# A change to a kernel

A Trainium2 kernel in raw Bass. Each change is traced through the code before it is run; then its result is given, and at the end why.

## The inputs

From the reference program:

~~~python
kernel_name = 'mk_conv_preact_d2_conv_nchw32_a29c12'
~~~

The reference program's inputs, by name, type and shape:

~~~text
x: float32 [16, 32, 256, 256]
L0_conv_w_c1: float32 [8, 32]
L0_conv_w_c2: float32 [128, 8]
L0_conv_weight1: float32 [4, 32, 32, 3, 3]
L0_conv_weight2: float32 [4, 32, 32, 3, 3]
L0_conv_weight3: float32 [4, 32, 32, 3, 3]
L1_conv_weight: float32 [32, 32, 64, 64]
L1_conv_bias: float32 [32, 1, 1]
~~~

## The kernel

This version passes the check below. Parts that the changes do not touch are left out, as marked.

~~~python
import numpy as np
import concourse.bass as bass
from concourse import mybir
from contextlib import ExitStack
P = 128
C = 32
IMG = 256
W2 = IMG + 2
E = 4
TAPS = 9
Q = 4
CHUNK = 2
NCH = 33
SLOTS = 3
# ... lines 15 to 20 left out
def constants():
    c4 = np.arange(P) // 4
    cq = np.arange(P) % C
# ... lines 24 to 26 left out
    ident = np.eye(P)
    q = np.arange(P) // C
    masks = np.zeros((P, 8))
# ... lines 30 to 34 left out
    return np.concatenate([same_group, to_group, to_channel, ident, groupq, masks], axis=1).astype(np.float32)
NCONST = 5 * P + 8
def build_convs(nc, x, w_c1, w_c2, w1, w2, w3, consts, x1d, stats1_d, S):
# ... lines 38 to 40 left out
    with ExitStack() as ctx:
        sb = lambda n, s, d=f32: ctx.enter_context(nc.sbuf_tensor(n, s, d))
        ps = lambda n, s, d=f32: ctx.enter_context(nc.psum_tensor(n, s, d))
        sem = lambda n: ctx.enter_context(nc.semaphore(n))
# ... lines 45 to 50 left out
        res = {k: sb(f"res_{k}", [P, n, IMG]) for k, n in (("C", 2), ("A", 6), ("B", 6), ("D", 4))}
        out = {k: sb(f"out_{k}", [P, n, IMG]) for k, n in (("C", 2), ("A", 6), ("B", 6), ("D", 4))}
        ring = [{k: sb(f"ring{n}_{k}", [P, 2, SLOTS * CHUNK, W2], f16) for k in "AB"} for n in range(3)]
# ... lines 54 to 93 left out
        bank = [[ps(f"bank{n}{i}", [P, 512]) for i in range(2)] for n in range(3)]
        prep_ps = ps("prep_ps", [P, 512])
        prep_ps2 = ps("prep_ps2", [P, 512])
        first_in = [sem(f"first{i}_in") for i in range(4)]
        loaded, sq_done, mx_done, sc_done, tr_done, ex_done, zeroed, dch, pch, ach, tiny, res_zeroed, rings_zeroed, passed = (
            sem(n) for n in ("loaded", "sq_done", "mx_done", "sc_done", "tr_done", "ex_done", "zeroed",
                             "dch", "pch", "ach", "tiny", "res_zeroed", "rings_zeroed", "passed"))
        x_here = {k: sem(f"x_here_{k}") for k in "CAB"}
        st_here = {k: sem(f"st_here_{k}") for k in "AB"}
        res_here = {k: sem(f"res_here_{k}") for k in "CABD"}
        stored = {k: sem(f"stored_{k}") for k in "CABD"}
        hi_ready = [sem(f"hi{n}_ready") for n in range(3)]
        lo_ready = [sem(f"lo{n}_ready") for n in range(3)]
        b_ready = [sem(f"b{n}_ready") for n in range(3)]
        conv_done = [sem(f"conv{n}_done") for n in range(3)]
        x1_ready, x1_stat, stat_read, bn1_aggr = (sem(n) for n in ("x1_ready", "x1_stat", "stat_read", "bn1_aggr"))
        w_mixed = [sem(f"w{n}_mixed") for n in range(3)]
        w_ready = [sem(f"w{n}_ready") for n in range(3)]
        mean_ready, gm_ready, e_ready, stq_ps, stq_ready, gap_ready, hid_ps, hid_ready, log_ps, lg_ready, exp_ready, \
            coeff_ready, stored_stats = (
                sem(n) for n in ("mean_ready", "gm_ready", "e_ready", "stq_ps", "stq_ready", "gap_ready", "hid_ps",
                                 "hid_ready", "log_ps", "lg_ready", "exp_ready", "coeff_ready", "stored_stats"))
        block = ctx.enter_context(nc.Block())
        def rows(t, s, r0, n):
            return t[s, :, bass.ds(r0, n, 4) if not isinstance(r0, int) else slice(r0, r0 + 4 * (n - 1) + 1, 4), :]
        @block.sync
        def _(sp):
# ... lines 121 to 163 left out
            with sp.Fori(0, S) as s:
                nxt = sp.snap((s + 1) % S)
                n0 = sp.snap(s * NCH)
                with sp.Fori(0, 3) as i:
# ... lines 168 to 193 left out
                sp.sem_inc(passed, 1)
                for g, buf, done in ((1, "A", 9), (2, "B", 10)):
                    sp.wait_ge(x1_ready, n0 + (3 * done + 1) + 1)
                    store_out(buf, s, 6 * done - 4)
# ... lines 198 to 216 left out
        def copy_b(engine, n, slot):
# ... lines 218 to 220 left out
            engine(v(b, 1, s0, 2), v(a, 0, s0, 2))
            if slot:
                return engine(v(b, 0, s0, 2), v(a, 1, s0 - 1, 2))
            engine(v(b, 0, 0, 1), v(a, 1, SLOTS * CHUNK - 1, 1))
            return engine(v(b, 0, 1, 1), v(a, 1, 0, 1))
# ... lines 226 to 231 left out
        @block.tensor
        def _(pe):
            pe.wait_ge(loaded, 6 * 16)
            pe.wait_ge(zeroed, 1)
            for k in range(18):
# ... lines 237 to 239 left out
                dst = (prep_ps, prep_ps2)[k % 2]
                nc.tensor.matmul(dst[:, 0:P], taps_view(m, n, dx), ident, start=True, stop=True).then_inc(tr_done, 1)
# ... lines 242 to 259 left out
            def conv(n, t, slot, count, first):
                pe.wait_ge(b_ready[n], count + (1 + CREDIT))
                emptied = x1_ready if n == 2 else lo_ready[n + 1]
                pe.wait_ge(emptied, (count if first else count - 1) + 1)
                r, s0, dst = ring[n], slot * CHUNK, bank[n][t % 2]
# ... lines 265 to 267 left out
                for dx in range(3):
                    for kind, w in terms:
                        for half, side in ((0, "B"), (1, "A")):
                            last = nc.tensor.matmul(dst[64 * half:64 * half + 64, 0:nb * IMG], w_now[n][:, w, 64 * dx:64 * dx + 64],
# ... lines 272 to 275 left out
            def step(n0, t, after=(None, None, None), weights=None):
                for n in range(3):
                    m = (t - n) % NCH
                    if m == 0 and t >= n:
                        pe.wait_ge(w_ready[n], weights)
# ... lines 281 to 288 left out
            step(0, 0, weights=2)
            step(0, 1, weights=2)
            with pe.Fori(0, S) as s:
                n0 = pe.snap(s * NCH)
                k1 = pe.snap(s + 1)
                step(n0, 2, weights=k1 + 1)
                with pe.Fori(0, 4) as i:
# ... lines 296 to 301 left out
                for t in range(30, NCH + 2):
                    step(n0, t, weights=k1 + 2)
        @block.scalar
        def _(act):
# ... lines 306 to 316 left out
            def b_ring(n, slot, count):
                act.wait_ge(lo_ready[n], count + 1 + 1)
                act.wait_ge(conv_done[n], count - 2 + CREDIT)
                copy_b(nc.scalar.copy, n, slot).then_inc(b_ready[n], 1)
            def hi(n, t, edges, count):
                act.wait_ge(conv_done[n - 1], count + (1 + CREDIT))
                act.wait_ge(conv_done[n], count - 2 + CREDIT)
                slot, src = t % SLOTS, bank[n - 1][t % 2]
                base = 1.0 / WSCALE if n == 1 else 1.0 / (WSCALE * HALF)
                for b, k, sc in spans(n, edges, base):
                    dst = ring[n]["A"][:, 0, slot * CHUNK + b:slot * CHUNK + b + k, 1:1 + IMG]
                    if sc is None:
                        last = nc.scalar.copy(dst, zero.unsqueeze(2).to_broadcast([P, 1, IMG]))
                        continue
                    last = nc.scalar.activation(dst, src[:, b * IMG:(b + k) * IMG].rearrange("p (b w) -> p b w", b=k),
# ... lines 332 to 343 left out
            with act.Fori(0, S) as s:
                n0 = act.snap(s * NCH)
                step(n0, 2)
                with act.Fori(0, 4) as i:
# ... lines 348 to 354 left out
        @block.vector
        def _(dve):
# ... lines 357 to 371 left out
            for n in range(3):
                for counter in (conv_done[n], b_ready[n]):
                    dve.sem_inc(counter, CREDIT)
                dve.sem_inc(lo_ready[n], 1)
                dve.sem_inc(w_ready[n], 1)
            for counter in (x1_ready, x1_stat, *stored.values()):
                dve.sem_inc(counter, 1)
# ... lines 379 to 389 left out
            for k in range(18):
# ... lines 391 to 394 left out
                src = (prep_ps, prep_ps2)[k % 2]
                nc.vector.tensor_scalar(ex[n][:, :, 2 * dx + m, :], src[:, 0:P].rearrange("p (e o) -> p e o", e=E),
# ... lines 397 to 413 left out
            def take_mean(k, nb):
                dve.sem_inc(passed, 1)
# ... lines 416 to 450 left out
            def lo(n, t, edges, count):
                dve.wait_ge(hi_ready[n], count + 1)
                dve.wait_ge(conv_done[n], count - 2 + CREDIT)
                slot, src = t % SLOTS, bank[n - 1][t % 2]
                base = 1.0 / WSCALE if n == 1 else 1.0 / (WSCALE * HALF)
                for b, k, sc in spans(n, edges, base):
# ... lines 457 to 460 left out
                    last = nc.vector.scalar_tensor_tensor(at(1), src[:, b * IMG:(b + k) * IMG].rearrange("p (b w) -> p b w", b=k),
                                                          sc, at(0), ALU.mult, ALU.subtract)
                last.then_inc(lo_ready[n], 1)
            def x1(t, buf, at_block, uses, bn_slot, count):
# ... lines 465 to 469 left out
                dst = out[buf][:, at_block:at_block + nb, :]
                nc.vector.scalar_tensor_tensor(dst, bank[2][t % 2][:, 0:nb * IMG].rearrange("p (b w) -> p b w", b=nb),
# ... lines 472 to 482 left out
            def step(n0, t, x1_args=None, edges=False, extra=None):
                m, up, down = (k % NCH for k in (t, t + 1, t - 1))
                lo(1, m, m if edges else None, n0 + t)
# ... lines 486 to 488 left out
                if t:
                    lo(2, down, down if edges else None, n0 + (t - 1))
# ... lines 491 to 509 left out
            with dve.Fori(0, S) as s:
# ... lines 511 to 515 left out
                with dve.Fori(0, 4) as i:
# ... lines 517 to 530 left out
                k2 = dve.snap(s + 2)
                for t in range(27, NCH + 2):
                    buf, first_t = ("A", 27) if t < 30 else ("B", 30) if t < 33 else ("D", 33)
                    u = None if t != first_t else s if buf == "D" else s * 5 + 4
                    extra = {27: (take_dev, k1, nb), 29: (take_hidden, k1, nb), 30: (take_coeff, k1, nb),
                             NCH - 1: (install, 0, n0 + NCH, k2), NCH: (install, 1, n0 + NCH, k2)}.get(t)
# ... lines 537 to 541 left out
                install(2, n0 + NCH, k2)
                dve.wait_ge(x1_stat, n0 + NCH + 1)
                dve.sem_inc(passed, 1)
# ... lines 545 to 548 left out
        @block.gpsimd
        def _(pool):
# ... lines 551 to 559 left out
            def norms_of(k, pb):
                pool.wait_ge(stq_ready, k + 1)
                pool.sem_inc(passed, 1)
# ... lines 563 to 568 left out
                pool.sem_inc(passed, 1)
            pk = [0]
            def link(ins, before):
# ... lines 572 to 574 left out
                pool.sem_inc(passed, 1)
            def weights(n, k, pb):
# ... lines 577 to 583 left out
                pool.sem_inc(passed, 1)
            def normalise(t, buf, at_block, here, count, pb):
                if here is not None:
                    pool.wait_ge(x_here[buf], here)
# ... lines 588 to 590 left out
                pool.sem_inc(passed, 1)
                s0 = (t % SLOTS) * CHUNK
                hi, lo = (ring[0]["A"][:, k, s0:s0 + CHUNK, 1:1 + IMG] for k in range(2))
# ... lines 594 to 597 left out
                src = x_in[buf][:, at_block:at_block + CHUNK, :]
                nc.gpsimd.tensor_scalar(hi, src, norm_now[:, 0:1], norm_now[:, 1:2], ALU.mult, ALU.add).then_inc(hi_ready[0], 1)
                link(nc.gpsimd.tensor_scalar(xn[:], src, norm_now[:, 0:1], norm_now[:, 1:2], ALU.mult, ALU.add), pb)
                pool.wait_ge(hi_ready[0], count + 1)
                nc.gpsimd.tensor_tensor(lo, xn[:], hi, ALU.subtract).then_inc(lo_ready[0], 1)
            def start(k, count, here, pb):
                pool.wait_ge(lo_ready[0], count + 1)
                pool.sem_inc(passed, 1)
                link(nc.gpsimd.tensor_scalar(norm_now[:], norm_next[:], 1.0, None, ALU.mult), pb)
                for n in range(3):
                    normalise(n, "C", 2 * n, here if n == 0 else None, count + n, pb)
                    pool.wait_ge(coeff_ready, k)
                    pool.wait_ge(w_ready[n], k)
                    pool.sem_inc(passed, 1)
                    weights(n, k, pb)
# ... lines 613 to 617 left out
            with pool.Fori(0, S) as s:
# ... lines 619 to 622 left out
                with pool.Fori(0, 4) as i:
# ... lines 624 to 635 left out
                start(s + 2, n0 + NCH, s * 64 + 128, pb)
                assert pk[0] == total, (pk[0], total)
                pk[0] = 0
M = 64
KY = 16
def spectral_constants():
    k = np.arange(M) + (IMG // 2 - M // 2)
    ang = 2 * np.pi * ((np.arange(IMG)[:, None] * np.append(k, k[-1] + 1)[None, :]) % IMG) / IMG
# ... lines 644 to 655 stand in the diff
    pick = (q[:, None] == 0) & (cc[:, None] == np.arange(C)[None, :])
    return np.concatenate([along_h, cos_part, sin_part, back_h, back_w, groupq, pick], axis=1).astype(np.float32)
MW2 = 2 * (M + 1)
NH = M + 1
WAVE = 256.0
XSCALE = 64.0
OFF_W, OFF_BACK = 2 * NH, 2 * NH + 4 * MW2
OFF_GROUP = OFF_BACK + 2 * IMG
# ... lines 664 to 693 stand in the diff
    NX = 4
    with ExitStack() as ctx:
        sb = lambda n, s, d=f32: ctx.enter_context(nc.sbuf_tensor("f_" + n, s, d))
        ps = lambda n, s: ctx.enter_context(nc.psum_tensor("f_" + n, s, f32))
        sem = lambda n: ctx.enter_context(nc.semaphore("f_" + n))
        cst = sb("cst", [P, NSPEC])
        part_w = lambda cs, wc: cst[:, OFF_W + (2 * cs + wc) * MW2:OFF_W + (2 * cs + wc + 1) * MW2]
        groupq = cst[:, OFF_GROUP:OFF_GROUP + P]
# ... lines 702 to 720 left out
        y = [sb(f"y{i}", [P, 2, 2, 4, M // 2]) for i in range(2)]
        y_mid = sb("y_mid", [P, 2, C])
        fs = [sb(f"fs{i}", [P, 2, 4, P]) for i in range(2)]
        f_mid = sb("f_mid", [C, P])
        b1 = [ps(f"b1{i}", [P, 2, 512]) for i in range(2)]
        b2 = [ps(f"b2{i}", [P, 512]) for i in range(2)]
        bs = [ps(f"bs{i}", [P, 512]) for i in range(2)]
        here, pch, dch, pw, sp_ready, now_ready, prep, norm_ready, rs_ready = (
            sem(n) for n in ("here", "pch", "dch", "pw", "sp_ready", "now_ready", "prep", "norm_ready", "rs_ready"))
        x_here = [sem(f"x_here{i}") for i in range(NX)]
        hi_ready = [sem(f"hi_ready{i}") for i in range(2)]
        lo_ready = [sem(f"lo_ready{i}") for i in range(2)]
        y_ps = [sem(f"y_ps{i}") for i in range(2)]
        y_ready = [sem(f"y_ready{i}") for i in range(2)]
        f_ps = [sem(f"f_ps{i}") for i in range(2)]
        f_ready = [sem(f"f_ready{i}") for i in range(2)]
        f_out = [sem(f"f_out{i}") for i in range(2)]
        mid_ps, mid_ready, mid_out, w_here, w_turned = (
# ... lines 739 to 745 stand in the diff
            sp.dma_start(mv[:], stats_d).then_inc(here, 16)
            def load(s, g):
                sp.dma_start(xt[g % NX][:], xv[s, :, 4 * g:4 * g + 4, :]).then_inc(x_here[g % NX], 16)
            for g in range(NX):
                load(0, g)
            for g in range(NX, 8):
                sp.wait_ge(lo_ready[g % 2], 2 * (g // 2 - 1))
                load(0, g)
            with sp.Fori(0, S - 1) as before:
                s = sp.snap(before + 1)
                n = sp.snap(before * 8)
                for g in range(8):
                    sp.wait_ge(lo_ready[g % 2], n + (2 * (g // 2) + 6))
                    load(s, g)
# ... lines 760 to 766 stand in the diff
            pe.wait_ge(here, 32)
            nc.tensor.matmul(bs[0][:, 0:S], groupq, mv[:, :, 0], start=True, stop=True).then_inc(pw, 1)
            pe.wait_ge(prep, 1)
            nc.tensor.matmul(bs[1][:, 0:S], groupq, var[:], start=True, stop=True).then_inc(pw, 1)
            pe.wait_ge(sp_ready, 1)
            nc.tensor.matmul(bs[0][:, 0:S * C], ones[:], spread[:, 0].rearrange("p s c -> p (s c)"), start=True, stop=True)
            nc.tensor.matmul(bs[1][:, 0:S * C], ones[:], spread[:, 1].rearrange("p s c -> p (s c)"), start=True, stop=True).then_inc(pw, 1)
            def over_h(buf, n):
                pe.wait_ge(lo_ready[buf], n * 2 + 2)
                pe.wait_ge(y_ready[buf], n + 1)
                for c in range(4):
                    for wc in range(2):
                        dst = b1[buf][:, wc, c * NH:(c + 1) * NH]
                        for a in range(2):
                            cols = slice(a * IMG + wc * P, a * IMG + (wc + 1) * P)
                            nc.tensor.matmul(dst, xh[buf][:, c, cols], wave[:, 0, a], start=(a == 0), stop=False)
                            nc.tensor.matmul(dst, xh[buf][:, c, cols], wave[:, 1, a], start=False, stop=False)
                            last = nc.tensor.matmul(dst, xl[buf][:, c, cols], wave[:, 0, a], start=False, stop=(a == 1))
                last.then_inc(y_ps[buf], 1)
            def over_w(buf, n):
                pe.wait_ge(y_ready[buf], n + 2)
                pe.wait_ge(f_ready[buf], n + 1)
                for k in range(4):
                    cs, wc = k // 2, k % 2
                    last = nc.tensor.matmul(b2[buf][:, 0:MW2], y[buf][:, wc, cs].rearrange("p c k -> p (c k)"),
                                            part_w(cs, wc), start=(k == 0), stop=(k == 3))
                last.then_inc(f_ps[buf], 1)
            pe.wait_ge(norm_ready, 1)
            with pe.Fori(0, S) as s:
                with pe.Fori(0, 4) as i:
                    n = pe.snap(s * 4 + i)
                    over_h(0, n)
                    over_h(1, n)
                    over_w(0, n)
                    over_w(1, n)
                pe.wait_ge(mid_ready, s + 1)
                for wc in range(2):
                    last = nc.tensor.matmul(bs[0][0:C, 0:MW2], y_mid[:, wc, :], part_w(0, wc), start=(wc == 0), stop=(wc == 1))
                last.then_inc(mid_ps, 1)
        @block.vector
        def _(dve):
# ... lines 808 to 812 left out
            for counters in (f_out, f_ps, y_ps, f_ready, y_ready, (mid_ps, mid_ready, mid_out)):
                for counter in counters:
                    dve.sem_inc(counter, 1)
            nc.vector.memset(ones[:], 1.0)
            link(nc.vector.memset(expo[:], -0.5))
            dve.wait_ge(here, 32)
# ... lines 819 to 833 left out
            link(nc.vector.tensor_scalar(gm[:, 1], gm[:, 1], 1.0 / (XSCALE * WAVE), None, ALU.mult))
# ... lines 835 to 842 left out
            for q in range(4):
                for sign in range(2):
                    pq = slice(q * C, (q + 1) * C)
# ... lines 846 to 851 left out
            def lo(g, j, n):
                dve.wait_ge(hi_ready[g % 2], n * 2 + (j + 1))
                part = lambda t: t[:, 2 * j:2 * j + 2, :].rearrange("p c w -> p (c w)")
                ch = 4 * g + 2 * j
                nc.vector.scalar_tensor_tensor(part(xl[g % 2]), part(xt[g % NX]), scale_now[:, ch:ch + 1], part(xh[g % 2]),
                                               ALU.mult, ALU.subtract).then_inc(lo_ready[g % 2], 1)
            def take_y(g, n, s):
# ... lines 859 to 863 left out
                made = b1[buf][:, :, 0:4 * NH].rearrange("p x (c k) -> p x c k", c=4)
                nc.vector.tensor_copy(y_mid[:, :, 4 * g:4 * g + 4], made[:, :, :, NH - 1])
                for wc in range(2):
                    last = nc.vector.tensor_copy(y[buf][:, wc], made[:, wc, :, 0:M].rearrange("p c (t k) -> p t c k", t=2))
                last.then_inc(y_ready[buf], 1)
            def sample(s, last):
                for p in range(4):
# ... lines 871 to 874 left out
                    if ahead:
                        lo(gx, 0, nx)
                    take_y(2 * p + 1, n, s)
                    if ahead:
                        lo(gx, 1, nx)
                        lo(gx + 1, 0, nx)
                        lo(gx + 1, 1, nx)
# ... lines 882 to 887 left out
            for g in range(2):
                for j in range(2):
                    lo(g, j, 0)
            with dve.Fori(0, S - 1) as s:
                sample(s, False)
            sample(S - 1, True)
        @block.gpsimd
        def _(pool):
# ... lines 896 to 909 stand in the diff
                act.wait_ge(x_here[g % NX], use * 16)
                act.wait_ge(y_ps[g % 2], n + 1)
                for j in range(2):
                    part = lambda t: t[:, 2 * j:2 * j + 2, :].rearrange("p c w -> p (c w)")
                    ch = 4 * g + 2 * j
                    nc.scalar.activation(part(xh[g % 2]), part(xt[g % NX]), ACT.Copy, scale=scale_now[:, ch:ch + 1]
                                         ).then_inc(hi_ready[g % 2], 1)
# ... lines 917 to 923 stand in the diff
                nc.scalar.activation(fs[half][:, 0, k, :].rearrange("p (t n) -> p t n", t=2), made[:, :, 0:M], ACT.Copy, scale=rs(0))
                nc.scalar.activation(fs[half][:, 1, k, 0:M], made[:, 0, M:0:-1], ACT.Copy, scale=rs(0))
                nc.scalar.activation(fs[half][:, 1, k, M:P], made[:, 1, M:0:-1], ACT.Copy, scale=rs(1)).then_inc(f_ready[buf], 1)
            def store(half, n, s):
# ... lines 928 to 934 stand in the diff
                nc.scalar.copy(rs_now[:].rearrange("p t g -> p t (g)"), rsq[:, :, bass.ds(s, 1), :].rearrange("p t s g -> p t (s g)")
                               ).then_inc(rs_ready, 1)
                act.wait_ge(rs_ready, s + 1)
                for p in range(4):
                    n = snap(s * 4 + p)
                    if not (last and p == 3):
                        if p == 3:
# ... lines 942 to 951 left out
                nc.scalar.activation(f_mid[:].rearrange("c (t n) -> c t n", t=2),
                                     bs[0][0:C, 0:MW2].rearrange("c (t n) -> c t n", t=2)[:, :, 0:M], ACT.Copy,
                                     scale=rs_mid[0:C]).then_inc(mid_ready, 1)
                act.wait_ge(mid_ready, s + 2)
                act.dma_start(fm_d[s], f_mid[:]).then_inc(mid_out, 16)
            for g in range(2):
                act.wait_ge(x_here[g], 16)
            load_weights(act, w, 0, wt, w_here)
            load_opposite(act, w, 0, wr, w_here)
            act.wait_ge(norm_ready, 1)
            act.wait_ge(now_ready, 1)
            for g in range(2):
                hi(g, 0, 1)
            with act.Fori(0, S - 1) as s:
                sample(s, False)
            sample(S - 1, True)
# ... lines 968 to 1058 stand in the diff
    NB = 4
    O_PS, O_READY, ONE = 2, 4, 1
    with ExitStack() as ctx:
        sb = lambda n, s: ctx.enter_context(nc.sbuf_tensor("i_" + n, s, f32))
        ps = lambda n, s: ctx.enter_context(nc.psum_tensor("i_" + n, s, f32))
        sem = lambda n: ctx.enter_context(nc.semaphore("i_" + n))
        back = sb("back", [P, 2 * IMG])
        back_h, back_w = back[:, 0:IMG], back[:, IMG:2 * IMG]
        bias_bc = sb("bias_bc", [P, C])
        t2 = [sb(f"t2{i}", [P, 16, P]) for i in range(2)]
        tt = sb("tt", [P, 16, M])
        u = [sb(f"u{i}", [P, IMG]) for i in range(2)]
        xt = [sb(f"xt{i}", [P, 4, 2 * IMG]) for i in range(NB)]
        ot = [sb(f"ot{i}", [P, 4, 2 * IMG]) for i in range(NB)]
        ub = [ps(f"ub{i}", [P, 512]) for i in range(2)]
        ob = [ps(f"ob{i}", [P, 512]) for i in range(4)]
        here, zeroed, u_ps, u_ready, o_ps, o_ready = (sem(n) for n in ("here", "zeroed", "u_ps", "u_ready", "o_ps", "o_ready"))
        t_here = sem("t_here")
        t2_ready = [sem(f"t2_ready{i}") for i in range(2)]
        x_here = [sem(f"x_here{i}") for i in range(NB)]
        gone = [sem(f"gone{i}") for i in range(NB)]
# ... lines 1080 to 1090 stand in the diff
            for g in range(NB):
                sp.dma_start(xt[g][:], xv[0, :, 4 * g:4 * g + 4, :]).then_inc(x_here[g], 16)
            def sample(s, n0, last):
                for g in range(8):
                    if g == 1:
                        sp.wait_ge(t2_ready[1], 2 * S + 1 if last else sp.snap(s * 2 + 3))
                        load_t(0 if last else sp.snap(s + 1))
                    sp.wait_ge(o_ready, n0 + (4 * g + 4 + O_READY))
                    sp.dma_start(ov[s, :, 4 * g:4 * g + 4, :], ot[g % NB][:]).then_inc(gone[g % NB], 16)
                    if last and g >= 8 - NB:
                        continue
                    at = s if g < 8 - NB else sp.snap(s + 1)
                    k = 4 * ((g + NB) % 8)
                    sp.dma_start(xt[g % NB][:], xv[at, :, k:k + 4, :]).then_inc(x_here[g % NB], 16)
            with sp.Fori(0, S - 1) as s:
                sample(s, sp.snap(s * C), False)
            sample(S - 1, (S - 1) * C, True)
            for b in range(NB):
                sp.wait_ge(gone[b], 16 * 2 * S + ONE)
            sp.wait_ge(t_here, 32 * (S + 1))
        @block.tensor
        def _(pe):
            pe.wait_ge(here, 32)
            def over_ky(c, n):
                if n is not None:
                    pe.wait_ge(u_ready, n - 1 + ONE)
                nc.tensor.matmul(ub[c % 2][:, 0:IMG], t2[c // 16][:, c % 16, :], back_h, start=True, stop=True).then_inc(u_ps, 1)
            pe.wait_ge(t2_ready[0], 3)
            over_ky(0, None)
            with pe.Fori(0, S) as s:
                n0 = pe.snap(s * C)
                for c in range(C):
                    if c + 1 == 16:
                        pe.wait_ge(t2_ready[1], s * 2 + 3)
                    if c + 1 == C:
                        pe.wait_ge(t2_ready[0], s * 2 + 5)
                    over_ky((c + 1) % C, n0 + (c + 1))
                    pe.wait_ge(u_ready, n0 + (c + 1) + ONE)
                    pe.wait_ge(o_ready, n0 + (c - 3) + O_READY)
                    for a in range(2):
                        last = nc.tensor.matmul(ob[c % 4][:, a * IMG:(a + 1) * IMG], u[c % 2][:, a * P:(a + 1) * P], back_w,
                                                start=True, stop=True)
                    last.then_inc(o_ps, 1)
        def spread(engine, copy, diagonal, h, half, k, used):
            engine.wait_ge(u_ps, used + ONE)
            cs = slice(8 * half, 8 * half + 8)
            ins = copy(t2[h][diagonal * M:(diagonal + 1) * M, cs, diagonal * M:(diagonal + 1) * M], tt[h * M:(h + 1) * M, cs])
            if half:
                ins.then_inc(t2_ready[h], 1)
        def spread_next(engine, copy, diagonal, c, n0, s):
            if c == 20:
                engine.wait_ge(t_here, s * 32 + 64)
            for at, h, half, used in ((20, 0, 0, 16), (24, 0, 1, 16), (28, 1, 0, 24), (31, 1, 1, 32)):
                if c == at:
                    spread(engine, copy, diagonal, h, half, s, n0 + used)
        @block.scalar
        def _(act):
            def sample(s, n0):
                for c in range(C):
                    act.wait_ge(u_ps, n0 + (c + 1) + ONE)
                    act.wait_ge(o_ps, n0 + (c - 1) + O_PS)
                    nc.scalar.copy(u[c % 2][:], ub[c % 2][:, 0:IMG]).then_inc(u_ready, 1)
                    spread_next(act, nc.scalar.copy, 0, c, n0, s)
            act.wait_ge(zeroed, 1)
            act.wait_ge(t_here, 32)
            for h in range(2):
                nc.scalar.copy(t2[h][0:M, :, 0:M], tt[h * M:(h + 1) * M]).then_inc(t2_ready[h], 1)
            with act.Fori(0, S) as s:
                sample(s, act.snap(s * C))
        @block.vector
        def _(dve):
            for counter, n in ((o_ps, O_PS), (o_ready, O_READY), *((v, ONE) for v in (u_ready, u_ps, *gone, *t2_ready))):
                dve.sem_inc(counter, n)
            nc.vector.memset(t2[0][:], 0.0)
            nc.vector.memset(t2[1][:], 0.0).then_inc(zeroed, 1)
            dve.wait_ge(zeroed, 1)
            dve.wait_ge(t_here, 32)
            for h in range(2):
                nc.vector.tensor_copy(t2[h][M:P, :, M:P], tt[h * M:(h + 1) * M]).then_inc(t2_ready[h], 1)
            dve.wait_ge(here, 32)
            with dve.Fori(0, S) as s:
                n0 = dve.snap(s * C)
                for c in range(C):
                    g = c // 4
                    b = g % NB
                    if c % 4 == 0:
                        dve.wait_ge(x_here[b], s * 32 + (g // NB) * 16 + 16)
                        dve.wait_ge(gone[b], s * 32 + (g // NB) * 16 + ONE)
                    dve.wait_ge(o_ps, n0 + (c + 1) + O_PS)
                    nc.vector.scalar_tensor_tensor(ot[b][:, c % 4, :], ob[c % 4][:], bias_bc[:, c:c + 1], xt[b][:, c % 4, :],
                                                   ALU.add, ALU.add).then_inc(o_ready, 1)
                    spread_next(dve, nc.vector.tensor_copy, 1, c, n0, s)
def build(nc, x, w_c1, w_c2, weight1, weight2, weight3, mode_w, bias, consts, spec, out):
    f32, S = mybir.dt.float32, x.shape[0]
# ... lines 1185 to 1195 stand in the diff
    build_inverse(nc, mixed_modes, x1, bias, spec, out, S)
_INS = ["x", "L0_conv_w_c1", "L0_conv_w_c2", "L0_conv_weight1", "L0_conv_weight2", "L0_conv_weight3",
        "L1_conv_weight", "L1_conv_bias"]
def kernel(**inputs):
    import concourse.bacc as bacc
    from concourse.bass_utils import run_bass_kernel_spmd
    nc = bacc.Bacc("TRN2", target_bir_lowering=False, num_devices=1)
    arrays = {f"in_{name}": np.ascontiguousarray(inputs[name]) for name in _INS}
# ... lines 1204 to 1210 left out
~~~

## The check

Each version is built for the chip and then run in the instruction-level simulator with its race detector on. The run must end, and the outputs must be finite and agree with the reference within bounds. A version can fail by a data race, a semaphore race, a deadlock, NaN or inf, wrong values, a read of memory that it has not written, or a refusal by the build. The simulator fills memory that was never written with NaN and refuses most reads of bytes that still belong to an earlier tile.

## Change 1, to the kernel above

~~~diff
--- before.py
+++ after.py
@@ -644,12 +644,14 @@
     c65, s65 = np.cos(ang), np.sin(ang)
     c, s = c65[:, :M], s65[:, :M]
     half = lambda a: a.reshape(2, P, -1).transpose(1, 0, 2).reshape(P, -1)
-    rows = np.concatenate([np.arange(0, 32, 2), np.arange(1, 32, 2)])
-    along_h = np.concatenate([c[:, rows], s[:, rows], c[:, 32:33]], 1).reshape(P, -1) * WAVE
+    along_h = np.concatenate([c[:, :32], s[:, :32], c[:, 32:33]], 1).reshape(P, -1) * WAVE
     cos_part = half(np.concatenate([c65, s65], 1))
     sin_part = half(np.concatenate([-s65, c65], 1))
     by_pair = np.concatenate([np.arange(0, IMG, 2), np.arange(1, IMG, 2)])
-    back_h = np.concatenate([c.T, s.T], 0)[:, by_pair]
+    i = np.arange(M // 2)
+    below = i - i % ROWS + ROWS - 1 - i % ROWS
+    ky = np.concatenate([i, np.where(below, M - below, M // 2)])
+    back_h = np.concatenate([c.T[ky], s.T[ky]], 0)[:, by_pair]
     back_w = np.concatenate([(c + s).T, (c - s).T], 0) / (IMG * IMG)
     q, cc = np.arange(P) // C, np.arange(P) % C
     groupq = (cc[:, None] // 2 == cc[None, :] // 2) / 8.0
@@ -664,30 +666,29 @@
 OFF_PICK = OFF_GROUP + P
 NSPEC = OFF_PICK + C
 ROWS = 4
-def mode_rows(f_d, fm_d, ky, cols):
-    order = lambda k: (k % 2) * 16 + k // 2
-    if ky == M // 2:
-        return fm_d[:, :, cols]
-    return f_d[:, 0, :, order(ky), cols] if ky < M // 2 else f_d[:, 1, :, order(M - ky), cols]
-def turn_rows(copy, wt, wr):
-    for g in range(2):
-        p = slice(g * M + C, (g + 1) * M)
-        for t in range(ROWS):
-            copy(wt[p, :, t, 0:1], wr[p, :, ROWS - 1 - t, 0:1])
-            last = copy(wt[p, :, t, 1:M], wr[p, :, ROWS - 1 - t, :0:-1])
-    return last
 def load_weights(engine, w, k, wt, here):
-    for g in range(2):
-        y0 = 32 * g + ROWS * k
-        engine.dma_start(wt[g * M:g * M + C], w[:, :, y0:y0 + ROWS, :].rearrange("i o t x -> i o (t x)")).then_inc(here, 16)
+    lo, n = M - ROWS * (k + 1) + 1, ROWS if k else ROWS - 1
+    dst = lambda p, r, m: wt[p * C:(p + 1) * C].rearrange("p (o t) x -> p o (t x)", t=ROWS)[:, :, r * M:(r + m) * M]
+    src = lambda y, m: w[:, :, y:y + m, :].rearrange("i o t x -> i o (t x)")
+    engine.dma_start(dst(0, 0, ROWS), src(ROWS * k, ROWS)).then_inc(here, 16)
+    engine.dma_start(dst(1, 0, n), src(lo, n)).then_inc(here, 16)
+    if not k:
+        engine.dma_start(dst(1, n, 1), src(M // 2, 1)).then_inc(here, 16)
 def load_opposite(engine, w, k, wr, here):
-    for g in range(2):
-        y0 = 32 * g + ROWS * k
-        lo, n = M - y0 - ROWS + 1, ROWS if y0 else ROWS - 1
-        p = slice(g * M + C, (g + 1) * M)
-        engine.dma_start(wr[p, :, 0:n], w[:, :, lo:lo + n, :].rearrange("i o t x -> i o (t x)")).then_inc(here, 16)
-        if n < ROWS:
-            engine.dma_start(wr[p, :, n], w[:, :, 0, :]).then_inc(here, 16)
+    lo, n = M - ROWS * (k + 1) + 1, ROWS if k else ROWS - 1
+    dst = lambda p, r, m: wr[p * C:(p + 1) * C].rearrange("p (o t) x -> p o (t x)", t=ROWS)[:, :, r * M:(r + m) * M]
+    src = lambda y, m: w[:, :, y:y + m, :].rearrange("i o t x -> i o (t x)")
+    engine.dma_start(dst(2, 0, n), src(lo, n)).then_inc(here, 16)
+    engine.dma_start(dst(3, ROWS - n, n), src(ROWS * k + ROWS - n, n)).then_inc(here, 16)
+    if not k:
+        engine.dma_start(dst(2, n, 1), src(0, 1)).then_inc(here, 16)
+        engine.dma_start(dst(3, 0, 1), src(M // 2, 1)).then_inc(here, 16)
+def weight_dmas(k):
+    return 16 * (2 if k else 3), 16 * (2 if k else 4)
+def turn_rows(copy, wt, wr, o0, n):
+    v = lambda t: t[2 * C:P].rearrange("p (o t) x -> p o t x", t=ROWS)[:, o0:o0 + n]
+    copy(v(wt)[:, :, :, 0], v(wr)[:, :, ::-1, 0])
+    return copy(v(wt)[:, :, :, 1:M], v(wr)[:, :, ::-1, :0:-1])
 def build_forward(nc, x1d, stats_d, spec, f_d, fm_d, w, wt, wr, S):
     f32, f16 = mybir.dt.float32, mybir.dt.float16
     ALU, ACT = mybir.AluOpType, mybir.ActivationFunctionType
@@ -739,7 +740,7 @@
             sem(n) for n in ("mid_ps", "mid_ready", "mid_out", "w_here", "w_turned"))
         block = ctx.enter_context(nc.Block())
         xv = x1d.rearrange("s p c a w -> s p c (a w)")
-        fv = f_d.rearrange("s m (g c) r n -> s (c r) m g n", c=4)
+        fv = f_d.rearrange("m t s (g c) r x -> m t s (c r) g x", c=4)
         @block.sync
         def _(sp):
             sp.dma_start(cst[:], spec).then_inc(here, 16)
@@ -760,7 +761,7 @@
             for b in range(NX):
                 sp.wait_ge(x_here[b], 16 * 2 * S)
             for half in range(2):
-                sp.wait_ge(f_out[half], 32 * S + 1)
+                sp.wait_ge(f_out[half], 64 * S + 1)
             sp.wait_ge(mid_out, 16 * S + 1)
         @block.tensor
         def _(pe):
@@ -896,14 +897,14 @@
             pool.wait_ge(prep, 2)
             nc.gpsimd.tensor_tensor(gm[:, 1], dev[:], expo[:], ALU.pow).then_inc(pch, 1)
             nc.gpsimd.tensor_tensor(root[:], raw[:], expo[:], ALU.pow).then_inc(pch, 1)
-            pool.wait_ge(w_here, 5 * 16)
+            pool.wait_ge(w_here, sum(weight_dmas(0)))
             pool.wait_ge(pch, 2)
             turned = [0]
             def copy(dst, src):
                 turned[0] += 1
                 nc.gpsimd.tensor_copy(dst, src).then_inc(w_turned, 1)
                 pool.wait_ge(w_turned, turned[0])
-            turn_rows(copy, wt, wr)
+            turn_rows(copy, wt, wr, 0, C)
         @block.scalar
         def _(act):
             def hi(g, n, use):
@@ -917,7 +918,7 @@
             def take_f(g, n, s):
                 buf, half, k = g % 2, g // 4, g % 4
                 if k == 0:
-                    act.wait_ge(f_out[half], s * 32 + 1)
+                    act.wait_ge(f_out[half], s * 64 + 1)
                 act.wait_ge(f_ps[buf], n + 2)
                 rs = lambda sign: rs_now[:, sign, g:g + 1]
                 made = b2[buf][:, 0:MW2].rearrange("p (t n) -> p t n", t=2)
@@ -928,7 +929,9 @@
                 for buf in range(2):
                     act.wait_ge(f_ready[buf], n + 2)
                 for m in range(2):
-                    act.dma_start(fv[s, :, m, 4 * half:4 * half + 4, :], fs[half][:, m]).then_inc(f_out[half], 16)
+                    for part in range(2):
+                        act.dma_start(fv[m, part, s, :, 4 * half:4 * half + 4, :], fs[half][:, m, :, part * M:(part + 1) * M]
+                                      ).then_inc(f_out[half], 16)
             def sample(s, last):
                 snap = (lambda v: v) if isinstance(s, int) else act.snap
                 nc.scalar.copy(rs_mid[:], gm[:, 1, bass.ds(s, 1)])
@@ -968,91 +971,106 @@
 def build_mix(nc, f_d, fm_d, w, t_d, wt, wr, S):
     f32 = mybir.dt.float32
     T = ROWS
+    NCK = M // 2 // T
+    XQ = 16
+    NQ = M // XQ
     with ExitStack() as ctx:
         sb = lambda n, s: ctx.enter_context(nc.sbuf_tensor("m_" + n, s, f32))
         ps = lambda n, s: ctx.enter_context(nc.psum_tensor("m_" + n, s, f32))
         sem = lambda n: ctx.enter_context(nc.semaphore("m_" + n))
-        ft = [sb(f"ft{i}", [P, 2, S, T, M]) for i in range(2)]
-        to = sb("to", [P, 2, S, M])
-        bank = [[ps(f"bank{i}{h}", [P, 512]) for h in range(4)] for i in range(2)]
-        here = [sem(f"here{i}") for i in range(2)]
-        wr_here, turned, emptied, passed, cleared = (sem(n) for n in ("wr_here", "turned", "emptied", "passed", "cleared"))
-        done = sem("done")
-        gone = sem("gone")
+        ft = [sb(f"ft{i}", [P, S, 2, T, M]) for i in range(2)]
+        to = sb("to", [P, S * 2 * T, M])
+        bank = [ps(f"bank{i}", [P, XQ, S * 2 * T]) for i in range(2)]
+        f_here = [sem(f"f_here{i}") for i in range(2)]
+        w_here = [sem(f"w_here{i}") for i in range(2)]
+        wr_here, turned, made, gone = (sem(n) for n in ("wr_here", "turned", "made", "gone"))
+        taken = [sem(f"taken{i}") for i in range(2)]
+        cleared = [sem(f"cleared{i}") for i in range(2)]
         block = ctx.enter_context(nc.Block())
-        NCK = M // 2 // T
-        re = lambda g: slice(g * M, g * M + C)
-        im = lambda g: slice(g * M + C, (g + 1) * M)
         @block.sync
         def _(sp):
             for k in range(NCK):
                 buf = k % 2
-                if k == 0:
-                    sp.sem_inc(here[0], 32)
                 if k:
                     sp.wait_ge(turned, k)
                     load_opposite(sp, w, k, wr, wr_here)
                 if k >= 2:
-                    sp.wait_ge(done, k - 1)
-                else:
-                    sp.wait_ge(cleared, k + 1)
-                for g in range(2):
-                    y0 = 32 * g + T * k
-                    for part, p in ((0, re(g)), (1, im(g))):
-                        for t in range(T):
-                            sp.dma_start(ft[buf][p, g, :, t, :], mode_rows(f_d, fm_d, y0 + t, slice(part * M, (part + 1) * M)).rearrange("b i n -> i b n")
-                                         ).then_inc(here[buf], 16)
+                    sp.wait_ge(made, (k - 1) * NQ)
+                for part in range(2):
+                    for g in range(2):
+                        p = slice((2 * part + g) * C, (2 * part + g + 1) * C)
+                        rows = lambda r, n: f_d[g, part, :, :, r:r + n, :].rearrange("b i r x -> i b (r x)")
+                        to_rows = lambda r, n: ft[buf][p, :, g, r:r + n, :].rearrange("p b t x -> p b (t x)")
+                        own = 1 if g and not k else 0
+                        if own:
+                            sp.dma_start(to_rows(0, 1), fm_d[:, :, part * M:(part + 1) * M].rearrange("b i x -> i b x")).then_inc(f_here[buf], 16)
+                        sp.dma_start(to_rows(own, T - own), rows(T * k + own, T - own)).then_inc(f_here[buf], 16)
                 if k:
-                    load_weights(sp, w, k, wt[buf], here[buf])
-            sp.wait_ge(gone, 32 * NCK)
+                    load_weights(sp, w, k, wt[buf], w_here[buf])
+            sp.wait_ge(gone, 16 * 8 * NCK)
         @block.tensor
         def _(pe):
-            def chunk(buf, n):
-                for kx in range(M):
-                    col = (kx % 16) * 2 * S
-                    for t in range(T):
-                        last = nc.tensor.matmul(bank[buf][kx // 16][t * C:(t + 1) * C, col:col + 2 * S], wt[buf][:, :, t, kx],
-                                                ft[buf][:, :, :, t, kx].rearrange("p g b -> p (g b)"), start=True, stop=True)
-                last.then_inc(done, 1)
-            with pe.Fori(1, NCK // 2 + 1) as k2:
-                for buf in range(2):
-                    pe.wait_ge(here[buf], k2 * (18 * 16))
-                    pe.wait_ge(turned, k2 * 2 + (buf - 1))
-                    pe.wait_ge(emptied, k2 * 2 + (buf - 1))
-                    pe.sem_inc(passed, 1)
-                    chunk(buf, k2)
+            for k in range(NCK):
+                buf, turn = k % 2, k // 2
+                pe.wait_ge(f_here[buf], 16 * (4 * (turn + 1) + (2 if buf == 0 else 0)))
+                if k:
+                    pe.wait_ge(w_here[buf], 32 * (turn if buf == 0 else turn + 1))
+                pe.wait_ge(turned, k + 1)
+                if k < 2:
+                    for i in range(2):
+                        pe.wait_ge(cleared[i], k + 1)
+                for q in range(NQ):
+                    n = k * NQ + q
+                    if n >= 2:
+                        for i in range(2):
+                            pe.wait_ge(taken[i], n - 1)
+                    for x in range(XQ):
+                        kx = q * XQ + x
+                        last = nc.tensor.matmul(bank[n % 2][:, x, :], wt[buf][:, :, kx],
+                                                ft[buf][:, :, :, :, kx].rearrange("p b g t -> p (b g t)"), start=True, stop=True)
+                    last.then_inc(made, 1)
+        def take(engine, copy, half, k, q):
+            n = k * NQ + q
+            engine.wait_ge(made, n + 1)
+            if k and q == 0:
+                engine.wait_ge(gone, 16 * 8 * k)
+            x0 = half * XQ // 2
+            copy(to[:, :, q * XQ + x0:q * XQ + x0 + XQ // 2], bank[n % 2][:, x0:x0 + XQ // 2, :].rearrange("p x c -> p c x")
+                 ).then_inc(taken[half], 1)
         @block.vector
         def _(dve):
-            dve.sem_inc(emptied, 2)
             dve.sem_inc(turned, 1)
-            def turn(k):
-                dve.wait_ge(wr_here, 16 * (2 * k))
-                if k >= 2:
-                    dve.wait_ge(done, k - 1)
-                turn_rows(nc.vector.tensor_copy, wt[k % 2], wr).then_inc(turned, 1)
-            def pack(k):
-                dve.wait_ge(done, k + 1)
-                if k:
-                    dve.wait_ge(gone, 32 * k)
-                for h in range(4):
-                    last = nc.vector.tensor_copy(to[:, :, :, 16 * h:16 * h + 16],
-                                                 bank[k % 2][h][:].rearrange("p (x g b) -> p g b x", g=2, b=S))
-                last.then_inc(emptied, 1)
-            for buf in range(2):
-                for g in range(2):
-                    last = nc.vector.memset(ft[buf][(1 - g) * M:(2 - g) * M, g].rearrange("p b t x -> p (b t x)"), 0.0)
-                last.then_inc(cleared, 1)
+            for i in range(2):
+                for part in range(2):
+                    p = slice((2 * part + 1) * C, (2 * part + 2) * C)
+                    last = nc.vector.memset(ft[i][p, :, 0].rearrange("p b t x -> p b (t x)"), 0.0)
+                last.then_inc(cleared[0], 1)
             for k in range(NCK):
+                for q in range(NQ):
+                    take(dve, nc.vector.tensor_copy, 0, k, q)
+                    if k + 1 < NCK:
+                        if q == 0:
+                            dve.wait_ge(wr_here, 32 * (k + 1))
+                        last = turn_rows(nc.vector.tensor_copy, wt[(k + 1) % 2], wr, q * (C // NQ), C // NQ)
                 if k + 1 < NCK:
-                    turn(k + 1)
-                pack(k)
+                    last.then_inc(turned, 1)
+        @block.gpsimd
+        def _(pool):
+            for i in range(2):
+                for part in range(2):
+                    p = slice(2 * part * C, (2 * part + 1) * C)
+                    last = nc.gpsimd.memset(ft[i][p, :, 1].rearrange("p b t x -> p b (t x)"), 0.0)
+                last.then_inc(cleared[1], 1)
         @block.scalar
         def _(act):
             for k in range(NCK):
-                act.wait_ge(emptied, k + 3)
+                for q in range(NQ):
+                    take(act, nc.scalar.copy, 1, k, q)
+                for half in range(2):
+                    act.wait_ge(taken[half], NQ * (k + 1))
                 for g in range(2):
-                    y0 = 32 * g + k * T
-                    act.dma_start(t_d[:, y0:y0 + T].rearrange("b t o x -> (t o) b x"), to[:, g]).then_inc(gone, 16)
+                    for t in range(T):
+                        act.dma_start(t_d[:, g, T * k + t].rearrange("b o x -> o b x"), to[t:P:T].rearrange("o (b g r) x -> o g r b x", g=2, r=T)[:, g, T - 1 - t if g else t]).then_inc(gone, 16)
 def build_inverse(nc, t_d, x1d, bias, spec, out_d, S):
     f32 = mybir.dt.float32
     ALU = mybir.AluOpType
@@ -1080,11 +1098,12 @@
         block = ctx.enter_context(nc.Block())
         xv = x1d.rearrange("s p c a w -> s p c (a w)")
         ov = out_d.rearrange("s c (p a) w -> s p c (a w)", p=P)
+        tv = t_d.rearrange("s g r o x -> s (g r) o x")
         @block.sync
         def _(sp):
             def load_t(s):
                 for h in range(2):
-                    sp.dma_start(tt[h * M:(h + 1) * M], t_d[s, :, 16 * h:16 * h + 16, :]).then_inc(t_here, 16)
+                    sp.dma_start(tt[h * M:(h + 1) * M], tv[s, :, 16 * h:16 * h + 16, :]).then_inc(t_here, 16)
             load_t(0)
             sp.dma_start(back[:], spec[:, OFF_BACK:OFF_BACK + 2 * IMG]).then_inc(here, 16)
             sp.dma_start(bias_bc[:], bias.rearrange("c a b -> (a b) c").to_broadcast([P, C])).then_inc(here, 16)
@@ -1185,11 +1204,11 @@
     scratch = lambda name, shape: nc.dram_tensor(name, shape, f32, kind="Internal").ap()
     x1 = scratch("x1", [S, P, C, 2, IMG])
     x1_stats = scratch("x1_stats", [P, S, 2])
-    modes, middle = scratch("modes", [S, 2, C, M // 2, 2 * M]), scratch("middle", [S, C, 2 * M])
-    mixed_modes = scratch("mixed_modes", [S, M, C, M])
+    modes, middle = scratch("modes", [2, 2, S, C, M // 2, M]), scratch("middle", [S, C, 2 * M])
+    mixed_modes = scratch("mixed_modes", [S, 2, M // 2, C, M])
     build_convs(nc, x, w_c1, w_c2, weight1, weight2, weight3, consts, x1, x1_stats, S)
     with ExitStack() as ctx:
-        weights = lambda name: ctx.enter_context(nc.sbuf_tensor(name, [P, C, ROWS, M], f32))
+        weights = lambda name: ctx.enter_context(nc.sbuf_tensor(name, [P, C * ROWS, M], f32))
         wt, wr = [weights(f"m_wt{i}") for i in range(2)], weights("m_wr")
         build_forward(nc, x1, x1_stats, spec, modes, middle, mode_w, wt[0], wr, S)
         build_mix(nc, modes, middle, mode_w, mixed_modes, wt, wr, S)
~~~

### Trace

1. Hunks in order.
   - Constants: `along_h` and `back_h` take new row orders.
   - Weight loaders and `turn_rows` are rewritten for `wt`/`wr` as `[P, C*ROWS, M]`, and `weight_dmas` is added.
   - Forward: `fv` has a new layout, `f_out` counts 64 per sample, and Pool waits on `sum(weight_dmas(0))`.
   - `build_mix` is rewritten: `ft`, `to`, two 4-bank `bank` tensors, and semaphores `f_here`, `w_here`, `made`, `taken`, `cleared`, `gone`, `turned`.
   - Inverse: `tv` replaces `t_d`. `build`: shapes of `modes`, `mixed_modes` and the weights change.

2. Size S. The old `bank[..][:].rearrange("p (x g b)", g=2, b=S)` covers 512 columns with x = 16, so S = 16. NCK = 8, NQ = 4, XQ = 16.

3. Space. PSUM: `[P, 16, 128]` fp32 is 8 KiB, four banks; two tensors fill all 16 KiB, as the eight old banks did. SBUF in the mix: `wt` twice plus `wr` is 96 KiB, `ft` 2 × 32 = 64, `to` 128*64*4 = 32, total 192 KiB. The Trainium skill's SBUF page gives about 208 KiB usable on trn2. It fits by about 16 KiB.

4. Does the forward row order still match? `along_h` now has cos rows 0..31, sin rows 0..31, then row 32. `y` keeps `(c k)` with k natural, so `b2` partitions are (c, ky). `fv` merges c (stride 32*64) with r (stride 64, count 32) into one 128-long dim, giving `[128, 4, 64]`; `fs[half][:, m, :, part*M:(part+1)*M]` is `[128, 4, 64]`. Row r of `modes[0]` is ky = r; row r of `modes[1]` is ky = 64 - r. The old `order()` permutation disappears with its constant. Consistent.

5. `f_out`: four DMAs per store, 64 per half per sample. The seed is 1, the wait `s * 64 + 1`, the final wait `64 * S + 1`. At s = 0 the seed passes it; at s = 15 it asks 961 = 15*64+1. Closed.

6. Weights for g = 0: `dst(0, 0, ROWS)` holds ky = 4k+t. For g = 1, lo = 61-4k, so slot t holds ky = 61-4k+t; at k = 0 these are 61, 62, 63 and then row 32 in slot 3. In `back_h`, position i = 4k+t has below = 4k+3-t, ky = 64-below = 61-4k+t, or 32 when below is 0 (k = 0, t = 3). They agree. `ROWS` is a global defined below `spectral_constants`; the call site is left out, and the name is needed only at call time.

7. Opposite weights. g = 0 needs (64-4k-t) mod 64 after reversal r = 3-t. `wr` block 2 slot r holds 61-4k+r = 64-4k-t; at k = 0 slot 3 gets row 0. g = 1 needs 64-(61-4k+t) = 4k+r; block 3 holds exactly this, and at k = 0 slot 0 gets row 32, whose opposite is itself. Column 0 stays and 1..63 reverse. Every slot of partitions 64-127 is written.

8. Are the reversed operands legal? `[:, :, ::-1, :0:-1]` gives partition, o, t (step -64) and x (step -1): three free dims, starting at partition 64 with 64 partitions. Negative steps already occur in `M:0:-1`. No later dim steps a partition. Legal by the printed rules.

9. Pool in the forward: 3 + 4 DMAs, 112; `sum(weight_dmas(0))` = 48 + 64 = 112. The local `copy` returns None and nothing uses its return. Closed.

10. `ft` contents. DMAs write block (part, g) at column group g; VectorE zeroes blocks 1 and 3 at group 0, Pool zeroes blocks 0 and 2 at group 1. Is the missing `cleared` wait in sync a race? The regions are disjoint, and PE waits `cleared[i]` at k+1 for k = 0 and 1. Every byte is written before the first read, and no DMA ever overwrites the zeros.

11. `f_here[0]`: chunk 0 has 6 DMAs (each part: 1 for g = 0, 2 for g = 1), 96 = 16*(4+2). Chunk 2: 160 = 16*(8+2). `f_here[1]` at chunk 1: 64. `w_here`: k = 1 asks 32, k = 2 asks 32 on buffer 0, k = 7 (turn 3) asks 128 on buffer 1, which chunks 1, 3, 5, 7 supply. A later load on the same semaphore is issued only after `made` passes (k-1)*4, beyond the PE wait in question, so no early completion can fill an older count.

12. Matmul. The stationary operand is `wt[:, :, kx]`, 128 columns (o t); the moving one flattens b, g, t at a common step of 64, count 128. Output is 512 B, never crossing a bank. All are single `start=True, stop=True`, so `has_written` clearing harms no open sum. The product covers every t against every r; the store picks the useful ones.

13. Bank reuse: n >= 2 waits both `taken` at n-1, meaning take n-2 is done. For n = 31 the wait is 30. In a take, VectorE reads x 0..7 (banks 0-1 of the tensor) and ScalarE x 8..15 (banks 2-3): no shared bank. PE is then on the other tensor. The PSUM collision rule is met.

14. `wt`/`wr` reuse. The turn for k+1 starts after take(k, 0), i.e. `made` >= 4k+1, so chunk k-1, which last read `wt[(k+1)%2]`, is finished; the tensor engine page says MATMULs complete in program order. `load_weights` touches partitions 0-63, the turn 64-127. `load_opposite(k)` waits `turned` >= k: seed 1, and the turn for k raises it to k+1, so `wr` is free. `wr_here` asks 32*(k+1), two DMAs per chunk.

15. Is there a cycle? VectorE at k needs `load_opposite(k+1)`, which needs turn k (already done in chunk k-1) and sync having passed `made` >= (k-1)*4, already true. PE needs `taken` from earlier takes only. ScalarE's stores need both `taken` at 4(k+1); VectorE reaches that without `gone` of chunk k. No cycle.

16. `to` reuse: each store round issues 8 DMAs, 128; both takes at q = 0 wait 128*k. The final wait is 1024. Reads of `to` follow both `taken` waits, ScalarE's own included.

17. The store uses `to[t:P:T]`: leading dim step 4 partitions, count 32; then b (step 512) and x. The DMA page forbids partition steps in non-leading dims; here the partition comes from dim 0. The exactly-one-row rule is stated for compute engines; for a DMA leading step of 4 the Trainium skill does not say. g = 0 takes r = t. g = 1 takes r = 3-t, ky = 64-(4k+3-t), matching step 6; at k = 0, t = 3 it is r = 0, the `fm_d` row.

18. Inverse: `tv` merges (g r) into 64 rows, as step 6's `back_h` order expects; the load is `[64, 16, 64]`, unchanged in size. `t_here` counts stay.

19. Weighing: counts, layouts and hazards all close. The riskiest new access is the strided-partition store of `to`, closed in order by `act.wait_ge(taken[half], NQ * (k + 1))` and in place by the partition lying in dim 0. The remaining doubt is the builder's view of that stride and of `::-1`. The forecast is a pass.

Verdict before the run: it passes the check (chance of passing: 83 in 100).

### Result

The version passed the check.

## Why change 1 passed

A near version failed with a semaphore race:

~~~text
SemaphoreRace: PE (I-4290) waits for semaphore $204 m_cleared >= 2, which can be met by Pool (I-4998) (incremented it to 1), DVE (I-4858) (incremented it to 2) and also by DVE (I-4858) (incremented it to 2), DVE (I-4860) (incremented it to 4): on hardware the wait may pass after either.
~~~

From that version to this one:

~~~diff
--- before.py
+++ after.py
@@ -984,6 +984,7 @@
         f_here = [sem(f"f_here{i}") for i in range(2)]
         w_here = [sem(f"w_here{i}") for i in range(2)]
-        wr_here, turned, cleared, made, taken, gone = (
-            sem(n) for n in ("wr_here", "turned", "cleared", "made", "taken", "gone"))
+        wr_here, turned, made, gone = (sem(n) for n in ("wr_here", "turned", "made", "gone"))
+        taken = [sem(f"taken{i}") for i in range(2)]
+        cleared = [sem(f"cleared{i}") for i in range(2)]
         block = ctx.enter_context(nc.Block())
         @block.sync
@@ -1017,9 +1018,11 @@
                 pe.wait_ge(turned, k + 1)
                 if k < 2:
-                    pe.wait_ge(cleared, 2 * (k + 1))
+                    for i in range(2):
+                        pe.wait_ge(cleared[i], k + 1)
                 for q in range(NQ):
                     n = k * NQ + q
                     if n >= 2:
-                        pe.wait_ge(taken, 2 * (n - 1))
+                        for i in range(2):
+                            pe.wait_ge(taken[i], n - 1)
                     for x in range(XQ):
                         kx = q * XQ + x
@@ -1034,5 +1037,5 @@
             x0 = half * XQ // 2
             copy(to[:, :, q * XQ + x0:q * XQ + x0 + XQ // 2], bank[n % 2][:, x0:x0 + XQ // 2, :].rearrange("p x c -> p c x")
-                 ).then_inc(taken, 1)
+                 ).then_inc(taken[half], 1)
         @block.vector
         def _(dve):
@@ -1042,5 +1045,5 @@
                     p = slice((2 * part + 1) * C, (2 * part + 2) * C)
                     last = nc.vector.memset(ft[i][p, :, 0].rearrange("p b t x -> p b (t x)"), 0.0)
-                last.then_inc(cleared, 1)
+                last.then_inc(cleared[0], 1)
             for k in range(NCK):
                 for q in range(NQ):
@@ -1058,5 +1061,5 @@
                     p = slice(2 * part * C, (2 * part + 1) * C)
                     last = nc.gpsimd.memset(ft[i][p, :, 1].rearrange("p b t x -> p b (t x)"), 0.0)
-                last.then_inc(cleared, 1)
+                last.then_inc(cleared[1], 1)
         @block.scalar
         def _(act):
@@ -1064,5 +1067,6 @@
                 for q in range(NQ):
                     take(act, nc.scalar.copy, 1, k, q)
-                act.wait_ge(taken, 2 * NQ * (k + 1))
+                for half in range(2):
+                    act.wait_ge(taken[half], NQ * (k + 1))
                 for g in range(2):
                     for t in range(T):
~~~

The easiest place to break it is PE's gate on the zeroed blocks of `ft`. VectorE clears blocks 1 and 3 at group 0 and Pool clears blocks 0 and 2 at group 1, each twice, once per buffer, and nothing printed orders the two engines.

The near version let both raise one semaphore: `last.then_inc(cleared, 1)` on each, with `pe.wait_ge(cleared, 2 * (k + 1))`. The first wait asks 2. One increment from each engine meets it, but so do two from VectorE, with Pool's zeros for `ft[0]` not yet written. The message names this wait, with Pool (I-4998) and DVE (I-4858) on one side and DVE (I-4858) and DVE (I-4860) on the other.

Here each engine has its own semaphore, `cleared[0]` and `cleared[1]`, and PE runs `pe.wait_ge(cleared[i], k + 1)` for both. Each count can then be reached only by that engine's own clears, in its order. The message supplies the rule that a wait must not be satisfiable by different increments when one that it did not count is ordered neither after the wait nor after those it counted.

The same split protects bank reuse: `pe.wait_ge(taken[i], n - 1)` replaces a shared `2 * (n - 1)`. With the shared count, two VectorE takes could reach 2 at n = 2 without ScalarE's; not run.

The trace in hindsight. Step 10 decided the case by finding the disjoint clears and the wait on `cleared[i]` at k+1; step 13 did so for `taken`. Neither says why one semaphore raised by both engines fails at these counts, which the near run shows for `cleared`, so the central reason was only implied; step 19 put the risk in the store of `to` instead. Recounted: 192 KiB of SBUF, 96 and 160 on `f_here[0]`, 112 on the forward weights, and 1024 on `gone` all hold. The pass settles, for the build and the simulator, the doubts on `to[t:P:T]` with its step of 4 and on `::-1`; it does not settle the chip. Step 6 rested on a left-out call site for `ROWS`.

To carry over. When a change makes two engines both signal one consumer, check whether its count can be reached by one engine's increments alone; here a semaphore per engine, with a wait on each, closes that.
